# A change to a kernel

A Trainium2 kernel in raw Bass. Each change is traced through the code before it is run; then its result is given, and at the end why.

## The inputs

From the reference program:

~~~python
kernel_name = 'mk_seq_preln_d2_jaxref_r8_a4e663'
~~~

The reference program's inputs, by name, type and shape:

~~~text
L0_attn_x: float32 [4, 512, 512]
L0_attn_attn_qkvw: float32 [512, 1536]
L0_attn_attn_qkvb: float32 [1536]
L0_attn_attn_ow: float32 [512, 512]
L0_attn_attn_ob: float32 [512]
L0_ffn_q_scales: float32 [512, 16]
L0_ffn_q_vals: int32 [512, 16, 32]
L0_ffn_bias: float32 [512]
L1_attn_wq: float32 [512, 512]
L1_attn_wk: float32 [512, 512]
L1_attn_wv: float32 [512, 512]
L1_attn_wo: float32 [512, 512]
L1_ffn_k0: bool [512, 512]
L1_ffn_s0: float32 []
L1_ffn_k1: bool [512, 512]
L1_ffn_s1: float32 []
L1_ffn_k2: bool [512, 512]
L1_ffn_s2: float32 []
~~~

## The kernel

This version passes the check below. Parts that the changes do not touch are left out, as marked.

~~~python
from contextlib import ExitStack
import numpy as np
import concourse.bass as bass
from concourse import mybir
B, T, C = 4, 512, 512
HEADS = 32
HD = C // HEADS
P = 128
KT = C // P
QT = T // P
TILES = B * QT
GROUPS = B * KT
GH = P // HD
QH = 4
PARTS = 3
NEG = -1e30
SCALE = HD ** -0.5
# ... lines 18 to 26 stand in the diff
F32 = mybir.dt.float32
F32R = mybir.dt.float32r
BF16 = mybir.dt.bfloat16
I32 = mybir.dt.int32
U8 = mybir.dt.uint8
AX_X = mybir.AxisListType.X
IDENT, MASK_S, MASK_ST = 0, P, 2 * P
COS, SIN, NSIN = 3 * P, 3 * P + QT, 3 * P + 2 * QT
# ... lines 35 to 50 left out
def wait(eng, sem, value):
    if not (isinstance(value, int) and value <= 0):
        eng.wait_ge(sem, value)
# ... lines 54 to 56 left out
class Memory:
    def __init__(self, nc, ctx, tag, side="left"):
        self.nc, self.ctx, self.tag, self.side, self.sems = nc, ctx, tag, side, []
    def sb(self, name, shape, dt=F32):
        return self.ctx.enter_context(self.nc.sbuf_tensor(f"{self.tag}_{name}", shape, dt, side=self.side))
    def bank(self, name):
        return self.ctx.enter_context(self.nc.psum_tensor(f"{self.tag}_{name}", [P, 512], F32))
    def sem(self, name):
        s = self.ctx.enter_context(self.nc.semaphore(f"{self.tag}_{name}"))
        self.sems.append(s)
        return s
    def clear_sems(self):
        with self.nc.Block() as block:
            @block.sync
            def _(sp):
                for s in self.sems:
                    sp.sem_clear(s)
def three_pass(pe, out, lhs_hi, lhs_lo, rhs_hi, rhs_lo, first, last):
    pe.matmul(out, lhs_hi, rhs_hi, start=first, stop=False)
    pe.matmul(out, lhs_hi, rhs_lo, start=False, stop=False)
    return pe.matmul(out, lhs_lo, rhs_hi, start=False, stop=last)
def over_batches(eng, tile):
    for qt in range(QT):
        tile(0, qt, True, True)
    with eng.Fori(1, B - 1) as b:
        for qt in range(QT):
# ... lines 83 to 94 stand in the diff
    with ExitStack() as ctx:
        m = Memory(nc, ctx, f"pre{layer}")
        if not rope:
            w_raw = m.sb("w_raw", [P, 2, KT, C])
            bias = m.sb("bias", [P, W3])
        eps = m.sb("eps", [P, 1])
# ... lines 101 to 106 left out
        std = m.sb("std", [P, 2, 1])
        rstd = m.sb("rstd", [P, 2, 1])
        qk = m.sb("qk", [P, 2, 2, C])
        turned = m.sb("turned", [P, 2, C])
        rest = m.sb("rest", [P, 2, C])
        parts = m.sb("parts", [P, 2, 2, PARTS, KT, 2 * P], BF16)
        xT_bank = m.bank("xT")
        out_bank = [m.bank(n) for n in ("q", "k", "v")]
        qkT_bank = [m.bank("qT"), m.bank("kT")]
        w_in = [m.sem(f"w_in{i}") for i in range(2)]
        bias_in, x_in = m.sem("bias_in"), m.sem("x_in")
        eps_set, w_hi_done, w_lo_done = m.sem("eps_set"), m.sem("w_hi_done"), m.sem("w_lo_done")
        ln_step, std_done, xn_done = m.sem("ln_step"), m.sem("std_done"), m.sem("xn_done")
        xT_done, xh_done, xl_done = m.sem("xT_done"), m.sem("xh_done"), m.sem("xl_done")
        mm_done = [m.sem(f"mm_{n}") for n in "qkv"]
        turn_done = [m.sem(f"turn_{n}") for n in "qk"]
        ev_done = [m.sem(f"evac_{n}") for n in "qkv"]
        qkT_done = [m.sem(f"{n}T_done") for n in "qk"]
        h_done = [m.sem(f"{n}h_done") for n in "qk"]
# ... lines 126 to 132 stand in the diff
        def vslice(b, kt):
            return V[:, bass.ds(b * (QT * C), QT * C)].rearrange("p (g k c) -> p g k c", g=KT, k=QT)[:, :, kt, :]
        with nc.Block() as block:
            @block.sync
            def _(sp):
                if not rope:
                    def load_x(j):
                        wait(sp, x_in, 16 * j)
# ... lines 141 to 150 stand in the diff
                    sp.dma_start(bias[:, :], io["L0_attn_attn_qkvb"].to_broadcast([P, W3])).then_inc(bias_in, 16)
                    load_weights(2)
                    for j in range(2, TILES):
                        load_x(j)
                with sp.Fori(0, B) as b:
                    for pair in range(2):
                        for n in range(2):
                            sp.wait_ge(l_done[n], 4 * b + 2 * pair + 2)
                            for part in range(PARTS):
                                dst = parts_dram[bass.ds(4 * b, KT), n, part, :, pair * 256:pair * 256 + 256]
# ... lines 161 to 167 stand in the diff
                    act.wait_ge(ln_step, 3 * j + 2)
                    act.activation(std[:, par, :], mean_var[:, par, 1:2], ACT.Sqrt, bias=eps[:, 0:1])\
                       .then_inc(std_done, 1)
# ... lines 171 to 215 stand in the diff
                def ln(j, par):
                    if layer == 0:
                        gated_wait(dve, gate, x_in, 16 * j + 16)
                    dve.bn_stats(stats[:, par, :], xtile(j)).then_inc(ln_step, 1)
# ... lines 220 to 222 left out
                    dve.reciprocal(rstd[:, par, :], std[:, par, :]).then_inc(ln_step, 1)
                    dve.wait_ge(ln_step, 3 * j + 3)
                    wait(dve, xT_done, j - 1)
                    dve.tensor_scalar(xn[:, par, :], xtile(j), mean_var[:, par, 0:1], rstd[:, par, 0:1],
                                      ALU.subtract, ALU.mult).then_inc(xn_done, 1)
# ... lines 228 to 231 left out
                def evacuate(b, kt, n):
                    j = 4 * b + kt
                    par = kt % 2
                    dve.wait_ge(mm_done[n], j + 1)
                    if n == 2:
                        dve.tensor_tensor(vslice(b, kt), out_bank[2][:, :].rearrange("p (g c) -> p g c", g=KT),
                                          bias[:, 2 * C:3 * C].rearrange("p (g c) -> p g c", g=KT), ALU.add)\
                           .then_inc(ev_done[2], 1)
                    elif not rope:
                        dve.tensor_tensor(qk[:, n, par, :], out_bank[n][:, :], bias[:, n * C:(n + 1) * C], ALU.add)\
                           .then_inc(ev_done[n], 1)
                    else:
                        dve.wait_ge(turn_done[n], j + 1)
                        x = out_bank[n][:, :].rearrange("p (i e) -> p e i", e=2)
                        t = turned[:, n, :].rearrange("p (i e) -> p e i", e=2)
                        o = qk[:, n, par, :].rearrange("p (i e) -> p e i", e=2)
                        dve.scalar_tensor_tensor(o[:, 0, :], x[:, 1, :], const[:, NSIN + kt:NSIN + kt + 1],
                                                 t[:, 0, :], ALU.mult, ALU.add)
                        dve.scalar_tensor_tensor(o[:, 1, :], x[:, 0, :], const[:, SIN + kt:SIN + kt + 1],
                                                 t[:, 1, :], ALU.mult, ALU.add).then_inc(ev_done[n], 1)
                def split(b, kt, n):
                    j = 4 * b + kt
                    pair, at = kt // 2, kt % 2 * P
                    piece = rest[:, n, :].rearrange("p (g t) -> p g t", g=KT)
                    dve.wait_ge(h_done[n], j + 1)
                    dve.tensor_tensor(piece, qkT_bank[n][:, :].rearrange("p (g t) -> p g t", g=KT),
                                      parts[:, pair, n, 0, :, at:at + P], ALU.subtract).then_inc(r_done[n], 1)
                    dve.wait_ge(m_done[n], j + 1)
                    dve.tensor_tensor(parts[:, pair, n, 2, :, at:at + P], piece,
# ... lines 261 to 290 stand in the diff
                def x_transpose(j, par):
                    pe.wait_ge(xn_done, j + 1)
                    wait(pe, xl_done, j)
                    for k in range(KT):
                        t = pe.transpose(xT_bank[:, k * P:(k + 1) * P], xn[:, par, k * P:(k + 1) * P], ident)
# ... lines 296 to 304 stand in the diff
                    mm.then_inc(mm_done[n], 1)
                def qk_transpose(j, par, n):
                    pe.wait_ge(ev_done[n], j + 1)
                    wait(pe, r_done[n], j)
                    for g in range(KT):
                        t = pe.transpose(qkT_bank[n][:, g * P:(g + 1) * P], qk[:, n, par, g * P:(g + 1) * P], ident)
                    t.then_inc(qkT_done[n], 1)
# ... lines 312 to 329 stand in the diff
    pool.wait_ge(step, n + 1)
    pool.tensor_tensor(lo, raw, hi, ALU.subtract).then_inc(step, 1)
    pool.wait_ge(step, n + 2)
def token_tile(heads, b, qt):
    return heads[:, bass.ds(b * (QT * C), QT * C)].rearrange("p (g q c) -> p g q c", g=KT, q=QT)[:, :, qt, :]
class Post0Weights:
    def __init__(self, nc, stack):
        m = Memory(nc, stack, "post0w")
        self.hi = m.sb("w_hi", [P, 2, KT, C], F32R)
        self.lo = m.sb("w_lo", [P, 2, KT, C], F32R)
# ... lines 340 to 342 left out
        self.raw = m.sb("w_raw", [P, 2, KT, C])
# ... lines 344 to 347 left out
    def load(self, sp, io):
        sp.dma_start(self.raw[:, 0, :, :], io["L0_attn_attn_ow"].rearrange("(k p) n -> p k n", p=P)).then_inc(self.w_in[0], 16)
        sp.dma_start(self.codes[:, :, :], io["L0_ffn_q_vals"].rearrange("(k p) n -> p k n", p=P)).then_inc(self.w_in[1], 16)
# ... lines 351 to 355 left out
        for n, name in enumerate(("L0_attn_attn_ob", "L0_ffn_bias")):
            sp.dma_start(self.bias[:, n, :], io[name].to_broadcast([P, C])).then_inc(self.w_in[2], 16)
# ... lines 358 to 374 left out
class Post1Weights:
    def __init__(self, nc, stack):
        m = Memory(nc, stack, "post1w")
        self.hi = m.sb("w_hi", [P, KT, C], F32R)
        self.lo = m.sb("w_lo", [P, KT, C], F32R)
# ... lines 380 to 384 left out
        self.raw = m.sb("w_raw", [P, KT, C])
# ... lines 386 to 388 left out
    def load(self, sp, io):
        sp.dma_start(self.raw[:, :, :], io["L1_attn_wo"].rearrange("(k p) n -> p k n", p=P)).then_inc(self.w_in[0], 16)
        for n in range(3):
            sp.dma_start(self.bits[:, n, :, :], io[f"L1_ffn_k{n}"].rearrange("(k p) n -> p k n", p=P))\
              .then_inc(self.w_in[1], 16)
            sp.dma_start(self.s_in[:, n:n + 1], io[f"L1_ffn_s{n}"].to_broadcast([P, 1])).then_inc(self.w_in[1], 16)
    def prepare(self, pool, part, const):
        if part == 0:
            pool.wait_ge(self.w_in[0], 16)
            split_by_pool(pool, self.hi[:, :, :], self.lo[:, :, :], self.raw[:, :, :], self.step, 0)
            pool.wait_ge(self.w_in[1], 96)
            pool.tensor_scalar(self.s2x[:, :], self.s_in[:, :], 2.0, None, ALU.mult)
        for n in ((), (0,), (1, 2))[part]:
            for k in range(KT):
# ... lines 403 to 409 stand in the diff
    with ExitStack() as stack:
        m = Memory(nc, stack, f"att{layer}", "right")
        q_rows = m.sb("q_rows", [P, 4, QH, T], BF16)
        k_rows = m.sb("k_rows", [P, 4, QH, T], BF16)
        v_group = m.sb("v_group", [P, 2, QT, GH, 2 * HD])
# ... lines 415 to 427 left out
        else:
            s_banks = stack.enter_context(nc.psum_tensor(f"att{layer}_s", [P, QT, 512], F32))
# ... lines 430 to 439 left out
        qk_in = [m.sem(f"qk_in{i}") for i in range(4)]
        s_tile, s_max = m.sem("s_tile"), m.sem("s_max")
        part_step, parts_ready, maxT_done = m.sem("part_step"), m.sem("parts_ready"), m.sem("maxT_done")
        max_copied = m.sem("max_copied")
        max_in = [m.sem(f"max_in{i}") for i in range(2)]
# ... lines 445 to 451 stand in the diff
            return st_bank[slot % ST_BANKS], slot - last
        def loads(t, par):
            return 8 * QK_DMAS * (t - par) + 16 * QK_DMAS
        post.stage(m)
        a_in = m.sem("a_in")
        with nc.Block() as block:
# ... lines 458 to 464 left out
                for t in range(head + 2 * pairs, GROUPS):
                    group(t, t % 2)
            @block.sync
# ... lines 468 to 478 stand in the diff
                        sp.dma_start(q_rows[QK_ROWS + part:QK_ROWS + part + 1, 2 * par + quad, :, :],
                                     max_rows[part * QH:(part + 1) * QH, quad, :]).then_inc(max_in[quad], 16)
                def group(t, par):
                    static = isinstance(t, int)
                    place_max(2 * t + 1, par, 1)
                    if not static or t + 2 < GROUPS:
                        sp.wait_ge(st_tile, 16 * (2 * t + 1))
                        load(t + 2, par, 0)
                    if not static or t + 1 < GROUPS:
                        place_max(2 * t + 2, 1 - par, 0)
                    if not static or t + 2 < GROUPS:
                        sp.wait_ge(st_tile, 16 * (2 * t + 2))
                        load(t + 2, par, 1)
# ... lines 492 to 499 stand in the diff
                    sp.dma_start(post.a_tile[:, qt, :].rearrange("p (g c) -> p g c", g=KT),
                                 token_tile(heads, 0, qt)).then_inc(a_in, 16)
                sp.wait_ge(a_in, 32)
            @block.gpsimd
            def _(pool):
                for par in range(2):
                    pool.memset(v_group[:, par, :, :, :], 1.0).then_inc(ones_set, 1)
                for buf in range(4):
                    pool.wait_ge(ones_set, 2 + buf)
                    pool.memset(k_rows[QK_ROWS:MAX_ROWS, buf, :, :], -1.0).then_inc(ones_set, 1)
# ... lines 510 to 512 left out
                def max_split(v, quad):
                    pool.wait_ge(s_max, 16 * (v + 1))
                    wait(pool, maxT_done, v)
# ... lines 516 to 526 left out
                def group(t, par):
                    wait(pool, pv_done, STEPS * (t - 1))
                    src = heads[:, bass.ds(t * C, C)].rearrange("p (k h d) -> p k h d", k=QT, h=GH)
# ... lines 530 to 543 left out
            def _(dve):
                dve.tensor_copy(identb[:, :], const[:, IDENT:IDENT + P]).then_inc(consts_set, 1)
                dve.tensor_copy(maskb[:, :, :], const[:, MASK_S:MASK_S + 2 * P].rearrange("p (a c) -> p a c", a=2))\
                   .then_inc(consts_set, 1)
                def head_max(v, quad, h):
                    for i in range(0, QT, SPAN):
                        qt = S_ORDER[i]
                        dve.wait_ge(s_tile, 16 * v + 4 * h + with_bank(i))
                        src = s_bank[qt] if causal else s_banks[:, qt:qt + SPAN, :]
                        dve.reduce_max(row_max[:, quad, qt:qt + SPAN, h:h + 1], src, AX_X)\
                           .then_inc(s_max, SPAN)
                def normalize(v, t, quad):
                    dve.wait_ge(oT_done, v + 1)
                    o = t_bank[:, :].rearrange("p (q h d) -> p q h d", q=QT, h=QH)
                    dve.reciprocal(sums[:, :, :], o[:, :, :, HD]).then_inc(sums_done, 1)
# ... lines 559 to 562 left out
                    dve.tensor_tensor(dst, o[:, :, :, 0:HD], inv, ALU.mult).then_inc(ctx_done, 1)
# ... lines 564 to 577 left out
            def _(act):
                def copy_max(v, quad):
                    act.wait_ge(maxT_done, v + 1)
                    act.activation(max_rows[:, quad, :], t_half[0:PARTS * QH, 0:T], ACT.Copy).then_inc(max_copied, 1)
# ... lines 582 to 584 left out
                def group(t, par):
                    first = isinstance(t, int) and t == 0
# ... lines 587 to 606 left out
            def _(pe):
# ... lines 608 to 639 left out
                def max_transpose(v):
                    pe.wait_ge(parts_ready, v + 1)
                    wait(pe, max_copied, v)
                    wait(pe, ctx_done, v - 2)
# ... lines 644 to 647 left out
                def out_transpose(v, maxima):
                    pe.wait_ge(o_copied, v + 1)
                    pe.wait_ge(max_copied, maxima)
                    wait(pe, ctx_done, v)
# ... lines 652 to 655 left out
                def group(t, par):
                    first = isinstance(t, int) and t == 0
                    last = isinstance(t, int) and t + 1 == GROUPS
                    for s in range(STEPS):
                        quad = s // QT
                        if s % QT == 0:
                            if not last:
                                pe.wait_ge(qk_in[2 * (1 - par) + quad], loads(t + 1, 1 - par))
                            pe.wait_ge(max_in[quad], 16 * PARTS * (t + 1))
# ... lines 665 to 683 left out
                for quad in range(2):
                    pe.wait_ge(qk_in[quad], loads(0, 0))
# ... lines 686 to 694 left out
def fetch_outputs(sp, heads, a_tile, b, qt, a_in, aT_done):
    j = QT * b + qt
    wait(sp, aT_done, j - 1)
# ... lines 698 to 701 left out
def low_part(dve, out, bank, high):
    return dve.tensor_tensor(out, bank, high, ALU.subtract)
def post0_phase(nc, io, X, heads, const, weights, qkv):
    w_hi, w_lo, bias, a_tile = weights.hi, weights.lo, weights.bias, weights.a_tile
    with ExitStack() as stack:
        m = Memory(nc, stack, "post0")
        eps = m.sb("eps", [P, 1])
# ... lines 709 to 711 left out
        xT_hi = m.sb("xT_hi", [P, 2, C], F32R)
        xT_lo = m.sb("xT_lo", [P, 2, C], F32R)
        xn = m.sb("xn", [P, 2, C])
        stats = m.sb("stats", [P, 6])
# ... lines 716 to 722 stand in the diff
        eps_set, next_in, next_split = m.sem("eps_set"), m.sem("next_in"), m.sem("next_split")
        a_in = [m.sem(f"a_in{i}") for i in range(2)]
        aT_done, ah_done, al_done = m.sem("aT_done"), m.sem("ah_done"), m.sem("al_done")
        xT_done, xh_done, xl_done = m.sem("xT_done"), m.sem("xh_done"), m.sem("xl_done")
        o_done, f_done = m.sem("o_done"), m.sem("f_done")
        ln_step, std_done, xn_done = m.sem("ln_step"), m.sem("std_done"), m.sem("xn_done")
        o_read, bias_added, x_final = m.sem("o_read"), m.sem("bias_added"), m.sem("x_final")
        def xtile(j):
            return X[:, bass.ds(j * C, C)]
        with nc.Block() as block:
# ... lines 733 to 762 stand in the diff
                def high(out, bank, ready, j, done):
                    act.wait_ge(ready, j + 1)
                    act.activation(out, bank, ACT.Copy).then_inc(done, 1)
                def a_high(j, par):
                    high(aT_hi[:, par, :], aT_bank[:, :], aT_done, j, ah_done)
                def ln_std(j):
                    act.wait_ge(ln_step, 3 * j + 2)
                    act.activation(std[:, :], mean_var[:, 1:2], ACT.Sqrt, bias=eps[:, 0:1]).then_inc(std_done, 1)
                def tile(b, qt, one, two):
                    j, par = QT * b + qt, qt % 2
                    if two:
                        a_high(j + 2, par)
                    high(xT_hi[:, par, :], xT_bank[:, :], xT_done, j, xh_done)
                    if one:
                        ln_std(j + 1)
                a_high(0, 0)
                a_high(1, 1)
                act.wait_ge(eps_set, 1)
                ln_std(0)
                over_batches(act, tile)
            @block.vector
            def _(dve):
                dve.memset(eps[:, :], EPS).then_inc(eps_set, 1)
# ... lines 786 to 788 left out
                def attended(j, par):
                    dve.wait_ge(o_done, j + 1)
                    dve.tensor_tensor(xtile(j), o_bank[par][:, :], xtile(j), ALU.add).then_inc(o_read, 1)
                    gated_wait(dve, gate, o_read, j + 1)
                    dve.bn_stats(stats[:, :], xtile(j)).then_inc(ln_step, 1)
                    gated_wait(dve, gate, ln_step, 3 * j + 1)
                    dve.bn_aggr(mean_var[:, :], stats[:, :]).then_inc(ln_step, 1)
                def normalized(j, par):
                    dve.wait_ge(std_done, j + 1)
                    dve.reciprocal(rstd[:, :], std[:, :]).then_inc(ln_step, 1)
                    dve.wait_ge(ln_step, 3 * j + 3)
                    wait(dve, xT_done, j - 1)
                    dve.tensor_scalar(xn[:, par, :], xtile(j), mean_var[:, 0:1], rstd[:, 0:1],
                                      ALU.subtract, ALU.mult).then_inc(xn_done, 1)
                def final(j, par):
                    dve.wait_ge(bias_added, j + 1)
                    dve.wait_ge(f_done, j + 1)
                    dve.tensor_tensor(xtile(j), f_bank[par][:, :], xtile(j), ALU.add).then_inc(x_final, 1)
# ... lines 807 to 825 left out
            def _(pe):
                ident = const[:, IDENT:IDENT + P]
                def a_transpose(b, qt):
                    wait(pe, al_done, QT * b + qt)
                    wait(pe, a_in[qt % 2], outputs_in(b, qt))
# ... lines 831 to 833 left out
                def x_transpose(j, par):
                    pe.wait_ge(xn_done, j + 1)
                    wait(pe, xl_done, j)
                    for k in range(KT):
                        t = pe.transpose(xT_bank[:, k * P:(k + 1) * P], xn[:, par, k * P:(k + 1) * P], ident)
                    t.then_inc(xT_done, 1)
# ... lines 840 to 844 left out
                def attended(j, par):
                    pe.wait_ge(al_done, j + 1)
                    wait(pe, o_read, j - 1)
                    product(o_bank[par], aT_hi[:, par, :], aT_lo[:, par, :], 0, o_done)
                def dequantized(j, par):
                    pe.wait_ge(xl_done, j + 1)
                    wait(pe, x_final, j - 1)
# ... lines 852 to 867 left out
def post1_phase(nc, X, heads, const, out, weights):
    a_tile, signs, s_in, s2x = weights.a_tile, weights.signs, weights.s_in, weights.s2x
    with ExitStack() as stack:
        m = Memory(nc, stack, "post1", "right")
        eps = m.sb("eps", [P, 1])
# ... lines 873 to 881 left out
        std = m.sb("std", [P, 1])
# ... lines 883 to 893 left out
        h_done, relu_done, hh_done, hl_done = m.sem("h_done"), m.sem("relu_done"), m.sem("hh_done"), m.sem("hl_done")
        x_final, x_out = m.sem("x_final"), m.sem("x_out")
        BANKS = 3 * QT
        def xtile(j):
            return X[:, bass.ds(j * C, C)]
        with nc.Block() as block:
            def over(eng, batch):
                batch(0, True)
                with eng.Fori(1, B - 1) as b:
                    batch(b, True)
                batch(B - 1, False)
            @block.sync
            def _(sp):
                for qt in range(2, QT):
                    fetch_outputs(sp, heads, a_tile, 0, qt, a_in, aT_done)
                def batch(b, more):
# ... lines 910 to 921 stand in the diff
                    act.wait_ge(aT_done, j + 1)
                    act.activation(aT_hi[:, par, :], aT_bank[:, :], ACT.Copy).then_inc(ah_done, 1)
                def ln_std(j):
                    act.wait_ge(ln_step, 3 * j + 2)
                    act.activation(std[:, :], mean_var[:, 1:2], ACT.Sqrt, bias=eps[:, 0:1]).then_inc(std_done, 1)
                def layer_high(b, n, features):
                    for k in features:
                        use = 2 * KT * b + KT * n + k
                        act.wait_ge(h_done, BANKS * b + KT * n + k + 1)
                        wait(act, hl_done, use - KT + 1)
                        act.activation(relu[:, k, :], h_bank[k % 2][:, :], ACT.Relu, scale=s2x[:, n:n + 1])\
                           .then_inc(relu_done, 1)
                        act.wait_ge(relu_done, use + 1)
                        act.activation(act_hi[:, n + 1, k, :], relu[:, k, :], ACT.Copy).then_inc(hh_done, 1)
# ... lines 936 to 941 left out
                def batch(b, more):
                    j = QT * (b + 1)
                    if more:
                        a_high(j, 0)
                    turn_high(b)
                    if more:
                        a_high(j + 1, 1)
                        ln_std(j)
                    layer_high(b, 0, range(KT))
                    if more:
                        a_high(j + 2, 0)
                        ln_std(j + 1)
                    layer_high(b, 1, range(KT // 2))
                    if more:
                        a_high(j + 3, 1)
                        ln_std(j + 2)
                    layer_high(b, 1, range(KT // 2, KT))
                    if more:
                        ln_std(j + 3)
# ... lines 961 to 969 left out
            def _(dve):
                dve.memset(eps[:, :], EPS).then_inc(eps_set, 1)
# ... lines 972 to 974 left out
                def attended(j, par):
                    dve.wait_ge(o_done, j + 1)
                    dve.tensor_tensor(xtile(j), o_bank[par % 2][:, :], xtile(j), ALU.add).then_inc(o_read, 1)
                    gated_wait(dve, gate, o_read, j + 1)
                    dve.bn_stats(stats[:, :], xtile(j)).then_inc(ln_step, 1)
                    gated_wait(dve, gate, ln_step, 3 * j + 1)
                    dve.bn_aggr(mean_var[:, :], stats[:, :]).then_inc(ln_step, 1)
                def normalized(j, par):
                    dve.wait_ge(std_done, j + 1)
                    dve.reciprocal(rstd[:, :], std[:, :]).then_inc(ln_step, 1)
                    dve.wait_ge(ln_step, 3 * j + 3)
                    dve.tensor_scalar(xn[:, par, :], xtile(j), mean_var[:, 0:1], rstd[:, 0:1],
                                      ALU.subtract, ALU.mult).then_inc(xn_done, 1)
# ... lines 988 to 992 left out
                def batch(b, more):
# ... lines 994 to 1032 left out
            def _(pe):
                ident = const[:, IDENT:IDENT + P]
                def a_transpose(b, qt):
                    wait(pe, al_done, QT * b + qt)
                    wait(pe, a_in[qt % 2], outputs_in(b, qt))
# ... lines 1038 to 1040 left out
                def attended(j, par):
                    pe.wait_ge(al_done, j + 1)
                    wait(pe, o_read, j - 1)
# ... lines 1044 to 1048 left out
                def bank_free(b, use):
                    if use < 2:
                        wait(pe, x_final, QT * b - 1 + use)
                    elif use < 2 * KT + 2:
                        pe.wait_ge(relu_done, 2 * KT * b + use - 1)
                    else:
                        pe.wait_ge(x_final, QT * b + use - 2 * KT - 1)
                def layer(b, n, outputs):
                    for o in outputs:
# ... lines 1058 to 1064 left out
                        mm.then_inc(h_done, 1)
                def last_layer(b):
                    for qt in range(QT):
# ... lines 1068 to 1075 left out
                        mm.then_inc(h_done, 1)
                def turn(b):
                    for qt in range(QT):
                        pe.wait_ge(xn_done, QT * b + qt + 1)
                        wait(pe, xl_done, QT * b + qt - 1)
                        for k in range(KT):
                            t = pe.transpose(xT_bank[qt % 2][:, k * P:(k + 1) * P], xn[:, qt, k * P:(k + 1) * P], ident)
                        t.then_inc(xT_done, 1)
                def batch(b, more):
                    j = QT * (b + 1)
                    if more:
                        a_transpose(b + 1, 0)
                    turn(b)
                    if more:
                        attended(j, 0)
                        a_transpose(b + 1, 1)
                    pe.wait_ge(xl_done, QT * b + QT)
                    layer(b, 0, range(KT))
                    if more:
                        attended(j + 1, 1)
                        a_transpose(b + 1, 2)
                    layer(b, 1, range(KT // 2))
                    if more:
                        attended(j + 2, 0)
                        a_transpose(b + 1, 3)
                    layer(b, 1, range(KT // 2, KT))
                    if more:
                        attended(j + 3, 1)
                    last_layer(b)
# ... lines 1105 to 1110 left out
                over(pe, batch)
def build(nc, io, out, phases=6):
    parts_dram = [nc.dram_tensor(f"qk_parts{i}", [GROUPS, 2, PARTS, P, T], BF16, kind="Internal").ap() for i in range(2)]
    with ExitStack() as ctx:
# ... lines 1115 to 1143 stand in the diff
ROWS = ("L0_attn_attn_qkvb", "L0_attn_attn_ob", "L0_ffn_bias", "L1_ffn_s0", "L1_ffn_s1", "L1_ffn_s2")
def lay_out(inputs):
    arrays = {}
    for name, a in inputs.items():
# ... lines 1148 to 1157 left out
def kernel(**inputs):
# ... lines 1159 to 1162 left out
    io = {name: nc.dram_tensor(f"in_{name}", a.shape, mybir.dt.from_np(a.dtype), kind="ExternalInput").ap()
# ... lines 1164 to 1168 left out
~~~

## The check

Each version is built for the chip and then run in the instruction-level simulator with its race detector on. The run must end, and the outputs must be finite and agree with the reference within bounds. A version can fail by a data race, a semaphore race, a deadlock, NaN or inf, wrong values, a read of memory that it has not written, or a refusal by the build. The simulator fills memory that was never written with NaN and refuses most reads of bytes that still belong to an earlier tile. The race detector takes semaphore waits and drains, with what follows from them, as order. Queue order serves between TensorE's matmuls and transposes, except in the row-tile case below; on another engine it does not order a compute instruction's write after an earlier compute instruction's read, whatever the distance. It also counts as data races, when nothing orders them, two engines on one PSUM bank and 32-partition quadrant, reads included; two matmuls from different row tiles of one tiling mode into one bank and quadrant; and two Pool instructions in which different Q7 cores both read or both write the same 16 partitions, the cores being counted from each operand's start partition. A wait on an engine's compute instruction covers its earlier compute instructions. Most reads of SBUF or PSUM bytes last written under another tensor's name are refused, padding included.

## Change 1, to the kernel above

~~~diff
--- before.py
+++ after.py
@@ -18,9 +18,8 @@
 EPS = 1e-5
 EXC = round(C * 0.8)
 INH = 0.8 / (1.0 - 0.8)
-Q_BLOCKS = (0, 1, 2, 0, 1, 0)
-K_BLOCKS = (0, 0, 0, 1, 1, 2)
-QK_ROWS = HD * len(Q_BLOCKS)
+BLOCKS = ((0, 3), (3, 2), (5, 1))
+QK_ROWS = HD * 6
 MAX_ROWS = QK_ROWS + PARTS
 ALU = mybir.AluOpType
 ACT = mybir.ActivationFunctionType
@@ -83,12 +82,14 @@
             tile(b, qt, True, True)
     for qt in range(QT):
         tile(B - 1, qt, qt < QT - 1, qt < QT - 2)
+def before(b, kt):
+    return (b, kt - 1) if kt else (b - 1, QT - 1)
 class QkvWeights:
     def __init__(self, nc, stack, layer, side):
         m = Memory(nc, stack, f"qkv{layer}", side)
         self.hi = m.sb("w_hi", [P, 3, KT, C], F32R)
         self.lo = m.sb("w_lo", [P, 3, KT, C], F32R)
-def pre_phase(nc, layer, io, X, V, parts_dram, const, weights):
+def pre_phase(nc, layer, io, X, V, parts_dram, parts_out, const, weights):
     rope = layer == 1
     W3 = 3 * C
     w_hi, w_lo = weights.hi, weights.lo
@@ -126,7 +127,7 @@
         r_done = [m.sem(f"{n}r_done") for n in "qk"]
         m_done = [m.sem(f"{n}m_done") for n in "qk"]
         l_done = [m.sem(f"{n}l_done") for n in "qk"]
-        parts_out = [m.sem(f"parts_out{n}") for n in range(2)]
+        const_in = m.sem("const_in")
         x_dram = io["L0_attn_x"].rearrange("b (t p) c -> b p t c", p=P)
         def xtile(j):
             return X[:, bass.ds(j * C, C)]
@@ -141,10 +142,11 @@
                         sp.dma_start(xtile(j), x_dram[j // QT][:, j % QT, :]).then_inc(x_in, 16)
                     def load_weights(n):
                         if n == 2:
-                            sp.wait_ge(w_lo_done, 1)
+                            sp.wait_ge(w_lo_done, KT)
                         sp.dma_start(w_raw[:, n % 2, :, :], w_dram[:, :, n * C:(n + 1) * C]).then_inc(w_in[n % 2], 16)
                     w_dram = io["L0_attn_attn_qkvw"].rearrange("(k p) n -> p k n", p=P)
                     load_x(0)
+                    sp.dma_start(const[:, :], io["consts"]).then_inc(const_in, 16)
                     load_weights(0)
                     load_weights(1)
                     load_x(1)
@@ -161,7 +163,7 @@
                                 sp.dma_start(dst.rearrange("g p t -> p g t"), parts[:, pair, n, part, :, :])\
                                   .then_inc(parts_out[pair], 16)
                 for pair in range(2):
-                    sp.wait_ge(parts_out[pair], B * 96)
+                    sp.wait_ge(parts_out[pair], (B - 1) * 96)
             @block.scalar
             def _(act):
                 def ln_std(j, par):
@@ -171,45 +173,54 @@
                 def x_high(j, par):
                     act.wait_ge(xT_done, j + 1)
                     act.activation(xT_hi[:, par, :], xT_bank[:, :], ACT.Copy).then_inc(xh_done, 1)
+                def turn(j, kt, n):
+                    if rope:
+                        act.wait_ge(mm_done[n], j + 1)
+                        act.activation(turned[:, n, :], out_bank[n][:, :], ACT.Copy,
+                                       scale=const[:, COS + kt:COS + kt + 1]).then_inc(turn_done[n], 1)
+                def split(b, kt, n):
+                    j = 4 * b + kt
+                    pair, at = kt // 2, kt % 2 * P
+                    act.wait_ge(qkT_done[n], j + 1)
+                    if kt % 2 == 0:
+                        wait(act, parts_out[pair], 96 * b)
+                    act.activation(parts[:, pair, n, 0, :, at:at + P],
+                                   qkT_bank[n][:, :].rearrange("p (g t) -> p g t", g=KT), ACT.Copy)\
+                       .then_inc(h_done[n], 1)
+                    act.wait_ge(r_done[n], j + 1)
+                    act.activation(parts[:, pair, n, 1, :, at:at + P],
+                                   rest[:, n, :].rearrange("p (g t) -> p g t", g=KT), ACT.Copy)\
+                       .then_inc(m_done[n], 1)
                 def tile(b, kt, xt, ln):
                     j = 4 * b + kt
+                    turn(j, kt, 0)
                     if xt:
                         x_high(j + 1, (kt + 1) % 2)
-                    if rope:
-                        for n in range(2):
-                            act.wait_ge(mm_done[n], j + 1)
-                            act.activation(turned[:, n, :], out_bank[n][:, :], ACT.Copy,
-                                           scale=const[:, COS + kt:COS + kt + 1]).then_inc(turn_done[n], 1)
+                    if not (isinstance(j, int) and j == 0):
+                        split(*before(b, kt), 1)
+                    turn(j, kt, 1)
                     if ln:
                         ln_std(j + 2, kt % 2)
                     if rope:
                         act.wait_ge(mm_done[2], j + 1)
                         act.activation(vslice(b, kt), out_bank[2][:, :].rearrange("p (g c) -> p g c", g=KT), ACT.Copy)\
                            .then_inc(ev_done[2], 1)
-                    pair, at = kt // 2, kt % 2 * P
-                    for n in range(2):
-                        act.wait_ge(qkT_done[n], j + 1)
-                        if kt % 2 == 0:
-                            wait(act, parts_out[pair], 96 * b)
-                        act.activation(parts[:, pair, n, 0, :, at:at + P],
-                                       qkT_bank[n][:, :].rearrange("p (g t) -> p g t", g=KT), ACT.Copy)\
-                           .then_inc(h_done[n], 1)
-                        act.wait_ge(r_done[n], j + 1)
-                        act.activation(parts[:, pair, n, 1, :, at:at + P],
-                                       rest[:, n, :].rearrange("p (g t) -> p g t", g=KT), ACT.Copy)\
-                           .then_inc(m_done[n], 1)
+                    split(b, kt, 0)
                 act.wait_ge(eps_set, 1)
+                act.activation(std[:, 1, :], eps[:, :], ACT.Sqrt)
                 ln_std(0, 0)
                 x_high(0, 0)
                 if not rope:
                     for n in range(3):
                         act.wait_ge(w_in[n % 2], 16 * (n // 2 + 1))
-                        act.activation(w_hi[:, n, :, :], w_raw[:, n % 2, :, :], ACT.Copy).then_inc(w_hi_done, 1)
+                        for k in range(KT):
+                            act.activation(w_hi[:, n, k, :], w_raw[:, n % 2, k, :], ACT.Copy).then_inc(w_hi_done, 1)
                         if n == 1:
                             ln_std(1, 1)
                 else:
                     ln_std(1, 1)
                 over_batches(act, tile)
+                split(B - 1, QT - 1, 1)
             @block.vector
             def _(dve):
                 dve.memset(eps[:, :], EPS).then_inc(eps_set, 1)
@@ -261,30 +272,34 @@
                                       parts[:, pair, n, 1, :, at:at + P], ALU.subtract).then_inc(l_done[n], 1)
                 def tile(b, kt, next_x, next_ln):
                     j = 4 * b + kt
+                    evacuate(b, kt, 0)
                     if next_x:
                         x_low(j + 1, (kt + 1) % 2)
-                    evacuate(b, kt, 0)
+                    if not (isinstance(j, int) and j == 0):
+                        split(*before(b, kt), 1)
                     evacuate(b, kt, 1)
                     if next_ln:
                         ln(j + 2, kt % 2)
                     if not rope:
                         evacuate(b, kt, 2)
                     split(b, kt, 0)
-                    split(b, kt, 1)
                 ln(0, 0)
                 x_low(0, 0)
                 if not rope:
                     for n in range(3):
-                        dve.wait_ge(w_hi_done, n + 1)
-                        dve.tensor_tensor(w_lo[:, n, :, :], w_raw[:, n % 2, :, :], w_hi[:, n, :, :], ALU.subtract)\
-                           .then_inc(w_lo_done, 1)
+                        for k in range(KT):
+                            dve.wait_ge(w_hi_done, KT * n + k + 1)
+                            dve.tensor_tensor(w_lo[:, n, k, :], w_raw[:, n % 2, k, :], w_hi[:, n, k, :], ALU.subtract)\
+                               .then_inc(w_lo_done, 1)
                         if n == 1:
                             ln(1, 1)
                 else:
                     ln(1, 1)
                 if not rope:
+                    dve.wait_ge(const_in, 16)
                     dve.wait_ge(bias_in, 16)
                 over_batches(dve, tile)
+                split(B - 1, QT - 1, 1)
             @block.tensor
             def _(pe):
                 ident = const[:, IDENT:IDENT + P]
@@ -296,9 +311,9 @@
                     t.then_inc(xT_done, 1)
                 def project(j, par, n):
                     wait(pe, ev_done[n], j)
-                    if not rope and isinstance(j, int) and j == 0:
-                        pe.wait_ge(w_lo_done, n + 1)
                     for k in range(KT):
+                        if not rope and isinstance(j, int) and j == 0:
+                            pe.wait_ge(w_lo_done, KT * n + k + 1)
                         mm = three_pass(pe, out_bank[n][:, :], xT_hi[:, par, k * P:(k + 1) * P],
                                         xT_lo[:, par, k * P:(k + 1) * P], w_hi[:, n, k, :],
                                         w_lo[:, n, k, :], k == 0, k == KT - 1)
@@ -312,18 +327,20 @@
                 def tile(b, kt, next_x, _):
                     j, par = 4 * b + kt, kt % 2
                     first = isinstance(j, int) and j == 0
-                    if next_x and not first:
-                        x_transpose(j + 1, 1 - par)
                     pe.wait_ge(xl_done, j + 1)
                     project(j, par, 0)
-                    if first:
-                        x_transpose(1, 1)
+                    if next_x:
+                        x_transpose(j + 1, 1 - par)
+                    if not first:
+                        qk_transpose(j - 1, 1 - par, 1)
                     project(j, par, 1)
+                    project(j, par, 2)
                     qk_transpose(j, par, 0)
-                    project(j, par, 2)
-                    qk_transpose(j, par, 1)
+                if not rope:
+                    pe.wait_ge(const_in, 16)
                 x_transpose(0, 0)
                 over_batches(pe, tile)
+                qk_transpose(TILES - 1, (TILES - 1) % 2, 1)
         m.clear_sems()
 def split_by_pool(pool, hi, lo, raw, step, n):
     pool.tensor_scalar(hi, raw, 1.0, None, ALU.mult).then_inc(step, 1)
@@ -403,7 +420,7 @@
                 mul = const[:, SGN_MUL + k:SGN_MUL + k + 1] if n else 2.0
                 add = const[:, SGN_ADD + k:SGN_ADD + k + 1] if n else -1.0
                 pool.tensor_scalar(self.signs[:, n, k, :], self.bits[:, n, k, :], mul, add, ALU.mult, ALU.add)
-def attention_phase(nc, layer, io, X, heads, parts_dram, const, post):
+def attention_phase(nc, layer, io, X, heads, parts_dram, parts_out, const, post):
     causal = layer == 1
     STEPS = 2 * QT
     SPAN = 1 if causal else 2
@@ -445,7 +462,7 @@
         st_tile, exp_done, pv_done = m.sem("st_tile"), m.sem("exp_done"), m.sem("pv_done")
         v_ready, o_copied, oT_done = m.sem("v_ready"), m.sem("o_copied"), m.sem("oT_done")
         sums_done, ctx_done = m.sem("sums_done"), m.sem("ctx_done")
-        QK_DMAS = 2 * len(Q_BLOCKS)
+        QK_DMAS = 12
         def st_use(s, h):
             slot = 4 * (s % 2) + h
             last = max(i for i in range(slot - 8, slot) if i % 8 % ST_BANKS == slot % ST_BANKS)
@@ -468,11 +485,12 @@
             def _(sp):
                 def load(t, par, quad):
                     buf = 2 * par + quad
-                    for rows, n, blocks in ((q_rows, 0, Q_BLOCKS), (k_rows, 1, K_BLOCKS)):
-                        for i, part in enumerate(blocks):
-                            src = parts_dram[bass.ds(t, 1), n, part, quad * 64:quad * 64 + 64, :]
-                            sp.dma_start(rows[i * HD:(i + 1) * HD, buf, :, :],
-                                         src.rearrange("o (h d) t -> d (o h) t", d=HD)).then_inc(qk_in[buf], 16)
+                    for k_part, (at, count) in enumerate(BLOCKS):
+                        for rows, n in ((q_rows, 0), (k_rows, 1)):
+                            for i in range(count):
+                                src = parts_dram[bass.ds(t, 1), n, k_part if n else i, quad * 64:quad * 64 + 64, :]
+                                sp.dma_start(rows[(at + i) * HD:(at + i + 1) * HD, buf, :, :],
+                                             src.rearrange("o (h d) t -> d (o h) t", d=HD)).then_inc(qk_in[buf], 16)
                 def place_max(v, par, quad):
                     sp.wait_ge(max_copied, v + 1)
                     for part in range(PARTS):
@@ -492,8 +510,10 @@
                 for t in range(2):
                     for quad in range(2):
                         load(t, t, quad)
+                for pair in range(2):
+                    sp.wait_ge(parts_out[pair], B * 96)
+                place_max(0, 0, 0)
                 post.load(sp, io)
-                place_max(0, 0, 0)
                 over_groups(sp, group, 1, 3)
                 sp.wait_ge(ctx_done, 2 * KT)
                 for qt in range(2):
@@ -716,7 +736,7 @@
         mean_var = m.sb("mean_var", [P, 2])
         std = m.sb("std", [P, 1])
         rstd = m.sb("rstd", [P, 1])
-        next_raw = m.sb("next_raw", [P, KT, C])
+        next_raw = m.sb("next_raw", [P, 2, KT, C])
         aT_bank, xT_bank = m.bank("aT"), m.bank("xT")
         o_bank = [m.bank(f"o{i}") for i in range(2)]
         f_bank = [m.bank(f"f{i}") for i in range(2)]
@@ -733,30 +753,45 @@
             @block.sync
             def _(sp):
                 def load_next(n):
-                    wait(sp, next_split, 2 * n)
+                    wait(sp, next_split, 2 * n - 2)
                     name = ("L1_attn_wq", "L1_attn_wk", "L1_attn_wv")[n]
-                    sp.dma_start(next_raw[:, :, :], io[name].rearrange("(k p) n -> p k n", p=P)).then_inc(next_in, 16)
+                    sp.dma_start(next_raw[:, n % 2, :, :], io[name].rearrange("(k p) n -> p k n", p=P)).then_inc(next_in, 16)
                 def tile(b, qt, one, two):
                     if two:
                         fetch_outputs(sp, heads, a_tile, b + (qt + 2) // QT, (qt + 2) % QT, a_in, aT_done)
-                    if isinstance(b, int) and b == 0 and qt % 2 == 0:
-                        load_next(qt // 2)
                     if isinstance(b, int) and b == B - 1 and qt == 0:
                         load_next(2)
+                load_next(0)
+                load_next(1)
                 over_batches(sp, tile)
             @block.gpsimd
             def _(pool):
-                def split_next(n):
+                def next_high(n):
                     pool.wait_ge(next_in, 16 * (n + 1))
-                    split_by_pool(pool, qkv.hi[:, n, :, :], qkv.lo[:, n, :, :], next_raw[:, :, :], next_split, 2 * n)
+                    pool.tensor_scalar(qkv.hi[:, n, :, :], next_raw[:, n % 2, :, :], 1.0, None, ALU.mult)\
+                        .then_inc(next_split, 1)
+                def next_low(n):
+                    pool.wait_ge(next_split, 2 * n + 1)
+                    pool.tensor_tensor(qkv.lo[:, n, :, :], next_raw[:, n % 2, :, :], qkv.hi[:, n, :, :], ALU.subtract)\
+                        .then_inc(next_split, 1)
                 def tile(b, qt, one, two):
                     j = QT * b + qt
                     pool.wait_ge(xn_done, j + 1)
                     pool.tensor_tensor(xtile(j), xtile(j), bias[:, 1, :], ALU.add).then_inc(bias_added, 1)
-                    if isinstance(b, int) and b == 0 and qt in (1, 3):
-                        split_next(qt // 2)
-                    if isinstance(b, int) and b == B - 1 and qt == 1:
-                        split_next(2)
+                    if isinstance(b, int) and b == 0:
+                        if qt == 1:
+                            next_high(0)
+                        if qt == 2:
+                            next_low(0)
+                        if qt == 3:
+                            next_high(1)
+                    if isinstance(b, int) and b == B - 1:
+                        if qt == 0:
+                            next_low(1)
+                        if qt == 1:
+                            next_high(2)
+                        if qt == 2:
+                            next_low(2)
                 over_batches(pool, tile)
             @block.scalar
             def _(act):
@@ -910,12 +945,16 @@
                     if more:
                         for qt in range(QT):
                             fetch_outputs(sp, heads, a_tile, b + 1, qt, a_in, aT_done)
+                over(sp, batch)
+            @block.gpsimd
+            def _(pool):
+                def batch(b, more):
                     for qt in range(QT):
-                        sp.wait_ge(x_final, QT * b + qt + 1)
-                        sp.dma_start(out[bass.ds(b, 1), qt * P:(qt + 1) * P, :].rearrange("o p c -> (o p) c"),
-                                     xtile(QT * b + qt)).then_inc(x_out, 16)
-                over(sp, batch)
-                sp.wait_ge(x_out, 16 * TILES)
+                        pool.wait_ge(x_final, QT * b + qt + 1)
+                        pool.dma_start(out[bass.ds(b, 1), qt * P:(qt + 1) * P, :].rearrange("o p c -> (o p) c"),
+                                       xtile(QT * b + qt)).then_inc(x_out, 16)
+                over(pool, batch)
+                pool.wait_ge(x_out, 16 * TILES)
             @block.scalar
             def _(act):
                 def a_high(j, par):
@@ -1115,29 +1154,24 @@
         m = Memory(nc, ctx, "main")
         X = m.sb("x", [P, TILES * C])
         const = m.sb("const", [P, CONSTS])
-        const_in = m.sem("const_in")
-        with nc.Block() as block:
-            @block.sync
-            def _(sp):
-                sp.dma_start(const[:, :], io["consts"]).then_inc(const_in, 16)
-                sp.wait_ge(const_in, 16)
+        parts_out = [[m.sem(f"parts_out{i}{n}") for n in range(2)] for i in range(2)]
         heads = m.sb("heads", [P, TILES * C])
         with ExitStack() as stack:
-            pre_phase(nc, 0, io, X, heads, parts_dram[0], const, QkvWeights(nc, stack, 0, "right"))
+            pre_phase(nc, 0, io, X, heads, parts_dram[0], parts_out[0], const, QkvWeights(nc, stack, 0, "right"))
         with ExitStack() as qkv_stack:
             with ExitStack() as stack:
                 post = Post0Weights(nc, stack)
                 if phases > 1:
-                    attention_phase(nc, 0, io, X, heads, parts_dram[0], const, post)
+                    attention_phase(nc, 0, io, X, heads, parts_dram[0], parts_out[0], const, post)
                 qkv = QkvWeights(nc, qkv_stack, 1, "right")
                 if phases > 2:
                     post0_phase(nc, io, X, heads, const, post, qkv)
             if phases > 3:
-                pre_phase(nc, 1, io, X, heads, parts_dram[1], const, qkv)
+                pre_phase(nc, 1, io, X, heads, parts_dram[1], parts_out[1], const, qkv)
         with ExitStack() as stack:
             post = Post1Weights(nc, stack)
             if phases > 4:
-                attention_phase(nc, 1, io, X, heads, parts_dram[1], const, post)
+                attention_phase(nc, 1, io, X, heads, parts_dram[1], parts_out[1], const, post)
             if phases > 5:
                 post1_phase(nc, X, heads, const, out, post)
 TURNED = ("L0_ffn_q_scales", "L0_ffn_q_vals", "L1_attn_wq", "L1_attn_wk", "L1_attn_wv")
~~~

### Trace

1. The diff, in order.
   - Constants: `BLOCKS` replaces `Q_BLOCKS`/`K_BLOCKS`; `QK_ROWS = HD * 6`. `before(b, kt)` is new.
   - `pre_phase`: takes `parts_out`, gains `const_in`, loads `const` itself, and counts `w_hi_done`/`w_lo_done` per k. The closing wait is `(B - 1) * 96`.
   - `pre_phase` engines: ACT, DVE and PE tiles are reordered, with the n=1 split one tile later; a dummy Sqrt writes `std[:, 1, :]`.
   - `attention_phase`: 12 DMAs per load in a new order; the `parts_out` wait for B*96 stands after the first four loads; `post.load` follows `place_max(0, 0, 0)`.
   - `post0_phase`: `next_raw` has two halves, `load_next(0)` and `load_next(1)` go up front, and the Pool split is halved into `next_high`/`next_low`.
   - `post1_phase`: output DMAs move to the Pool queue. `build`: the const block is gone and four `parts_out` semaphores sit in `main`.

2. `BLOCKS`. Part 0 gives q slots 0,1,2 with parts 0,1,2 and k slots 0..2 with part 0. Part 1 gives q slots 3,4 with parts 0,1 and k part 1. Part 2 gives slot 5 with q part 0 and k part 2. These equal the old tuples, and 2*(3+2+1)=12 matches `QK_DMAS`.

3. Const. In layer 0 PE waits `const_in` 16 before `x_transpose(0, 0)`, and DVE waits it too. ACT reads `const` only under `rope`. Layer 1 neither increments nor waits it. Closed.

4. Weight counts. DVE waits `KT*n+k+1`, so 1..12. PE at j=0 waits `w_lo_done` at the same number. `load_weights(2)` waits 4, which is all four low parts of n=0; each waited on its high part, so both reads of `w_raw[:, 0]` are over. `w_in[0]` then reaches 32, as ACT expects.

5. Dummy Sqrt into `std[:, 1, :]`, then `ln_std(1, 1)` writes it again. Is the pair ordered? DVE waits `std_done` 1, set by the later `ln_std(0, 0)`, which covers the dummy; its later `ln_step` increments reach 5, which ACT awaits. `eps` is read after `eps_set`. Ordered.

6. Reordered pre tile, j=0. PE: project(0,0), x_transpose(1), project 1, project 2, qk_transpose(0,·,0). `x_transpose(1)` needs `xn_done` 2; DVE does `ln(1,1)` after the n=1 weights and ACT does `ln_std(1,1)` there. Nothing in that chain needs project(0,1). For j=5, `qk_transpose(4, 0, 1)` needs `ev_done[1]` 5 and `r_done[1]` 4, both from DVE's tile 4. ACT's and DVE's split of 4 follow x_high(6)/x_low(6), which need only the x_transpose that PE issued before. At the end each engine does one more n=1 item for tile 15. No cycle appears.

7. Buffers there. `qk[:, 1, par]` is rewritten after `mm_done[1]` j+1, later on PE than the transpose of j-2. `xT_hi` of parity j+1 is rewritten after `xT_done` j+2, issued after project(j-1, 2). `turned[n]` is rewritten after `mm_done[n]`, whose matmuls waited `ev_done[n]` j. The qkT banks pass PE → ACT → DVE → PE through `qkT_done`, `h_done` and `r_done`. All hold.

8. `parts_out`. Can batch 3's increments meet 288 early? ACT waits 96*3 in `split(3, 0, 0)` and `split(3, 2, 0)` before the `l_done` counts that let SP issue batch 3's DMAs of that pair. So 288 comes from batches 0-2 alone. The four early loads read groups 0 and 1, which are batch 0. Later groups follow the 384 wait.

9. Batch 3 may still be reading `parts` while attention begins. Printed early writes such as those to `q_rows`, `k_rows` and `v_group` go to the right side. The left-side weights are filled from what `post.load` loads after the 384 wait, and Pool's printed `prepare` waits `w_in`. The full right-side total rests on left-out lines, so no fault is shown. Whether Pool reaches a `w_in` wait before the first `max_split` is also in left-out lines.

10. Post0 loads. `load_next(n)` does `wait(sp, next_split, 2 * n - 2)`: for n=0 the value is -2 and for n=1 it is 0, and `wait` skips both. SP therefore issues two DMAs back to back, into `next_raw[:, 0]` and `next_raw[:, 1]`, both with `.then_inc(next_in, 16)`. For n=2 the value is 2, so `next_low(0)` is done before half 0 is overwritten; that part holds.

11. The consumer: `next_high(0)` does `pool.wait_ge(next_in, 16)` and reads `next_raw[:, 0]`. Does 16 mean that load 0 has landed? The Trainium skill (DMA: Bandwidth & Descriptors) says completion is not FIFO per issuing engine, and that two DMAs in flight on one semaphore can fill each other's count. By that rule alone, load 1's engine increments can meet the 16 while part of load 0 is missing.

12. Does something else order them? Pool's other wait is `xn_done`, which these DMAs do not raise. SP never waits `next_in`. In the old code `load_next(1)` waited `next_split` 2, which Pool raised only after seeing `next_in` 16, so one DMA at a time was counted. That wait is now a no-op. `load_x` keeps such a wait (`x_in`, 16*j), and `w_in` in `pre_phase` and `a_in` in Post0 use one semaphore per slot. Groups such as `parts_out` at 96 wait for a whole sum. This wait for 16 out of a possible 32 stands alone, and the ambiguity is present on every run.

13. Remaining Post0. `next_high(1)` waits 32, the sum of both loads, before load 2 is counted: load 2 is issued from SP's tile(B-1, 0) and waits only `next_split` 2. Could load 2 run beside load 1? `next_low(0)` needs only `next_high(0)`, so this is loose as well, unless other tile waits hold it back. `next_low(n)` waits 2n+1, matching the increments 1,3,5.

14. Post1 output. Pool waits `x_final` QT*b+qt+1, then DMAs, and the final `x_out` 16*16 is a whole sum. A plain DMA from Pool is legal. Closed.

15. Weighing: the pre and attention phases hold on the printed lines. The first fault met is in post0, where `next_in` ≥ 16 can be met by either of two unordered DMAs. The data hazard on `next_raw[:, 0]` follows from it, but the ambiguous wait is the root and comes first. The forecast is a semaphore race.

Verdict before the run: it fails with a semaphore race (chance of passing: 7 in 100).

### Result

The version passed the check.

## Why change 1 passed

A near version deadlocked:

~~~text
DeadlockException: Deadlock detected!
simulate(): machine quiescent with 9 timeline(s) still parked — deadlock:
  Core 0: PL waits for an instruction of its own.
  The program has branches, so an instruction said to be still to come may never run.
  Core 0: PL is stuck at I-4329 (TensorTensor, kernel.py:777): post0_next_split (Sem166) is 1 and must be >= 3. PL I-4329 (TensorTensor, kernel.py:777) would add 1, but PL is stuck at it; 4 more instructions would add to it.
[cut]
~~~

From that version to this one (the hunks that bear on the fault; 3 others are left out):

~~~diff
--- before.py
+++ after.py
@@ -781,8 +779,18 @@
                     pool.wait_ge(xn_done, j + 1)
                     pool.tensor_tensor(xtile(j), xtile(j), bias[:, 1, :], ALU.add).then_inc(bias_added, 1)
-                    if isinstance(b, int) and b == 0 and qt > 0:
-                        (None, next_high, next_low, next_high)[qt](qt // 2 if qt < 3 else 1)
-                    if isinstance(b, int) and b == B - 1 and qt < 3:
-                        (next_low, next_high, next_low)[qt]((1, 2, 2)[qt])
+                    if isinstance(b, int) and b == 0:
+                        if qt == 1:
+                            next_high(0)
+                        if qt == 2:
+                            next_low(0)
+                        if qt == 3:
+                            next_high(1)
+                    if isinstance(b, int) and b == B - 1:
+                        if qt == 0:
+                            next_low(1)
+                        if qt == 1:
+                            next_high(2)
+                        if qt == 2:
+                            next_low(2)
                 over_batches(pool, tile)
             @block.scalar
~~~

The pass rests on the order of Pool's split halves. `next_low(n)` waits `next_split` for `2 * n + 1`, and only earlier halves on the same queue raise it.

Here Pool issues high 0, low 0, high 1, low 1, high 2, low 2. The count goes 1, 2, 3, 4, 5, 6, and the low waits ask for 1, 3 and 5, so each is met. `load_next(2)` waits for 2, when both readers of half 0 are done.

The near version chose its call by tuple: `(None, next_high, next_low, next_high)[qt](qt // 2 if qt < 3 else 1)`. At `qt` 2 it picks `next_low` with argument `2 // 2`, which is 1. Only `next_high(0)` has run, so the count is 1 while the wait asks for 3. Pool queues the missing increments behind that wait. The message says exactly this: `post0_next_split` is 1 and must be >= 3, and PL waits for an instruction of its own. `if qt == 2: next_low(0)` prevents it. The rule comes from the code and the message.

Three other hunks between the versions are not printed, so what else differs cannot be read here. The message names only `post0_next_split`.

Why the detector accepted the two loads on `next_in` is not printed.

The trace in hindsight. Step 15, resting on steps 11 and 12, went wrong as a forecast of the checker. They quoted `pool.wait_ge(next_in, 16)` against two unwaited loads and did not follow the `xn_done` wait back to PE's wait for `a_in[0]`, a DMA that SP issues after both loads. The check's text lists order from waits and drains, and does not say how it treats increments of two DMAs on one queue, so "present on every run" was unsupported. The skill page's caution stands for two loads that nothing else orders: they may fill each other's count. No chip run was made (not run).

Step 13 left load 2 beside load 1 as "loose as well". It skipped that, at tile `(B - 1, 0)`, `fetch_outputs` comes first and does `wait(sp, aT_done, j - 1)` with `j` 14. Progress that far depends on `bias_added` through `final` and `x_final`, and Pool passes `next_high(1)`, which waited for 32, before its batch 1 additions. So load 2 is likely ordered behind load 1; part of PE's tile is left out. Its counts 1, 3, 5 were right.

To carry over. When a split into halves is spread over tiles of one in-order queue, list the calls with their evaluated arguments and run the semaphore count through them. When a change lets two DMAs in flight share a semaphore, treat a wait for a partial sum as a hazard unless other waits order them or the waiter behind them, and follow the waiter's earlier waits before forecasting that this checker will refuse it.
